# A change to a kernel

A Trainium2 kernel in raw Bass. Each change is traced through the code before it is run; then its result is given, and at the end why.

## The inputs

The reference program's inputs, by name, type and shape:

~~~text
x: float32 [2, 512, 128]
ctx_1024: float32 [2, 77, 128]
mask_Bx1xSxS2_if1: int32 [2, 1, 512, 77]
g_xattn: float32 [4]
g_ffn: float32 [4]
L0_xattn_Wq: float32 [128, 128]
L0_xattn_bq: float32 [128]
L0_xattn_Wo: float32 [128, 128]
L0_xattn_bo: float32 [128]
L0_ffn_w1: float32 [128, 512]
L0_ffn_b1: float32 [512]
L0_ffn_w2: float32 [512, 128]
L0_ffn_b2: float32 [128]
L1_xattn_Wq: float32 [128, 128]
L1_xattn_bq: float32 [128]
L1_xattn_Wk: float32 [128, 8]
L1_xattn_bk: float32 [8]
L1_xattn_Wv: float32 [128, 8]
L1_xattn_bv: float32 [8]
L1_xattn_Wo: float32 [128, 128]
L1_xattn_bo: float32 [128]
L1_ffn_gate_w: float32 [16, 128]
L1_ffn_w_gate_up: float32 [16, 128, 128]
L1_ffn_w_down: float32 [16, 64, 128]
L1_ffn_shared_w_gate: float32 [352, 128]
L1_ffn_shared_w_up: float32 [352, 128]
L1_ffn_shared_w_down: float32 [128, 352]
L1_ffn_shared_gate_w: float32 [1, 128]
L2_xattn_wq: float32 [128, 128]
L2_xattn_bq: float32 [128]
L2_xattn_wk: float32 [128, 128]
L2_xattn_bk: float32 [128]
L2_xattn_wv: float32 [128, 128]
L2_xattn_bv: float32 [128]
L2_xattn_wo: float32 [128, 128]
L2_xattn_bo: float32 [128]
L2_ffn_router_w: float32 [32, 128]
L2_ffn_router_b: float32 [32]
L2_ffn_weights1: float32 [32, 128, 32]
L2_ffn_bias1: float32 [32, 32]
L2_ffn_weights2: float32 [32, 32, 128]
L2_ffn_bias2: float32 [32, 128]
L3_xattn_Wq: float32 [128, 128]
L3_xattn_Wk: float32 [128, 128]
L3_xattn_Wv: float32 [128, 128]
L3_xattn_gru_wi: float32 [384, 128]
L3_xattn_gru_wh: float32 [384, 128]
L3_xattn_gru_bi: float32 [384]
L3_xattn_gru_bh: float32 [384]
L3_xattn_slot_norm_w: float32 [128]
L3_xattn_input_norm_w: float32 [128]
L3_ffn_rhs: float32 [128, 128]
~~~

## The kernel

This version passes the check below. Parts that the changes do not touch are left out, as marked.

~~~python
from contextlib import ExitStack
import numpy as np
import concourse.bass as bass
from concourse import mybir
ALU = mybir.AluOpType
ACT = mybir.ActivationFunctionType
AX = mybir.AxisListType
F32 = mybir.dt.float32
F32R = mybir.dt.float32r
BF16 = mybir.dt.bfloat16
I32 = mybir.dt.int32
P = 128
B = 2
S = 512
D = 128
T = S // P
# ... lines 17 to 39 left out
ROUND = 1.5 * 2.0 ** 23
# ... lines 41 to 59 left out
    at, out = 0, {}
# ... lines 61 to 83 left out
SHARED = len(SHC)
# ... lines 85 to 88 left out
        self.key, self.us, self.after = key, us, after
        self.engine, self.phase, self.half, self.args = key[0], key[1], key[2], key[3:]
        self.later, self.left, self.end = 0.0, us, None
def all_steps():
    steps = {}
    def chain(b):
        def step(phase, *args, after=(), then=None, **takes):
            previous = list(after)
            for engine, us in takes.items():
                key = engine, phase, b, *args
                steps[key] = Step(key, us, previous + (then or {}).get(engine, []))
                previous = [key]
# ... lines 101 to 107 left out
def prepare_steps(step):
    at = of(PREPARATION)
    step("keys_in", 0, pe=0.3, act=0.3, dve=1.66, pool=1.7)
    step("mask_parts", dve=0.9)
    step("masks", after=[at("dve", "mask_parts")], pe=0.87, act=0.96)
    for layer in range(3):
        before = [at("dve", "values_in", layer - 1)] if layer else [at("dve", "keys_in", 0)]
        step("values_in", layer, then={"dve": before}, pe=1.4, dve=1.25)
    for layer in (1, 2):
        step("keys_in", layer, after=[at("pe", "keys_in", layer - 1)], then={"dve": [at("dve", "keys_in", layer - 1)]},
             pe=0.3, act=0.33, dve=1.22, pool=1.7)
    step("out_bias", act=0.1)
    step("out_bias", pe=0.67)
    step("out_bias", after=[at("act", "out_bias"), at("pe", "out_bias")], dve=1.7)
    step("slots_in", 0, act=2.0, dve=2.6)
    step("slots_in", 1, after=[at("dve", "slots_in", 0)], pe=0.25, act=0.3)
    step("slots_in", 2, after=[at("act", "slots_in", 1)], pe=0.55, act=0.55)
    step("slots_in", 2, dve=1.13)
    step("slots_in", 3, after=[at("act", "slots_in", 2)], pe=2.8, act=1.0)
    step("slots_in", 3, after=[at("pe", "slots_in", 3)], dve=0.3)
    step("slots_in", 4, after=[at("dve", "slots_in", 2)], pe=0.55, act=0.45)
    step("slots_in", 4, after=[at("pe", "slots_in", 4)], dve=0.2)
def half_steps(b, step):
    at, prepared = of(b), of(PREPARATION)
    def in_order(engine, phase, *args):
        return [at(engine, phase, *args[:-1], args[-1] - 1)] if args[-1] else []
    def norm(stage, after=()):
        for h in range(2):
            step("norm", stage, h, after=list(after) + in_order("dve", "norm", stage, h),
                 then={"pool": in_order("pool", "norm", stage, h)}, dve=0.62, pool=0.9)
        if stage < 7:
# ... lines 139 to 147 stand in the diff
        step(phase, c, after=after + in_order("pe", phase, c), pe=0.9 if c else 1.12,
             **({"act": 0.5} if (phase, c) == ("down2", chunks - 1) else {}))
    def attention(stage, layer):
        bias(stage)
        turn(stage)
        step("query", layer, after=[at("act", "turn", stage)], then={"act": [prepared("act", "keys_in", 0)]},
             pe=0.86, act=0.58, dve=0.65)
        for t in range(T):
            ready = [at("act", "query", layer), prepared("dve", "keys_in", layer)]
            if not layer:
                ready.append(prepared("dve", "mask_parts"))
            step("maxima", layer, t, after=ready + in_order("pe", "maxima", layer, t),
                 then={"dve": in_order("dve", "maxima", layer, t)}, pe=0.25 if layer else 0.88, dve=1.53)
        step("max_rows", layer, after=[at("dve", "maxima", layer, T - 1)], pe=0.45, act=0.5)
        for j in range(NJ):
            ready = [at("act", "max_rows", layer), at("dve", "query", layer), prepared("pool", "keys_in", layer)]
            if not layer:
                ready.append(prepared("act", "masks"))
            step("scores", layer, j, after=ready + in_order("pe", "scores", layer, j), pe=0.95 if layer else 1.95, act=1.95)
        for j in range(NJ):
            evicted = {"act": 0.5} if j == NJ - 1 else {}
            for phase, made in (("sums", 0), ("values", layer)):
                step(phase, layer, j, after=[at("act", "scores", layer, j), prepared("dve", "values_in", made)]
                     + in_order("pe", phase, layer, j), pe=0.86, **evicted)
        step("sum_rows", layer, after=[at("act", "sums", layer, NJ - 1)], pe=0.44, dve=0.92)
        step("spread", layer, after=[at("dve", "sum_rows", layer)], then={"dve": [at("act", "values", layer, NJ - 1)]},
             pe=0.44, dve=0.6)
        step("project", stage, layer, after=[at("dve", "spread", layer)], then={"dve": [at("pool", "bias", stage)]},
             pe=0.88, dve=0.65)
        norm(stage + 1, [at("dve", "project", stage, layer)])
    norm(0)
    attention(0, 0)
    bias(1)
    turn(1)
    for m in range(C0):
        step("hidden0", m, after=[at("act", "turn", 1)] + in_order("pe", "hidden0", m), pe=0.86,
             **{"act" if m % 2 else "dve": 0.62})
        down("down0", m, C0, [at("act" if m % 2 else "dve", "hidden0", m)])
    step("back", 1, after=[at("pe", "down0", C0 - 1), at("pool", "bias", 1)], dve=0.65)
    norm(2, [at("dve", "back", 1)])
    attention(2, 1)
    turn(3)
    step("gates1", after=[at("act", "turn", 3)], pe=0.92, dve=3.0, act=0.2)
    step("weights_turn", after=[at("act", "gates1")], dve=1.97, pe=0.43, act=0.5)
    for k in range(PIECES):
        step("gate", k, after=[at("act", "turn", 3)] + in_order("pe", "gate", k),
             then={"act": in_order("act", "gate", k) + ([at("dve", "up", k - 2)] if k > 1 else [])}, pe=0.86, act=0.5)
        step("up", k, after=[at("act", "turn", 3)] + in_order("pe", "up", k),
             then={"dve": in_order("dve", "up", k) + [at("act", "gate", k)]}, pe=0.86, dve=0.6)
# ... lines 197 to 199 left out
    for c in range(C1):
        step("weigh", c, after=[at("act", "weights_turn"), prepared("act", "slots_in", 0)] + in_order("pe", "weigh", c),
             then={"dve": [at("dve", "up", SHARED + c)]}, pe=0.22, dve=0.6)
        down("down1", c, C1, [at("dve", "weigh", c)])
    step("back", 3, after=[at("pe", "down1", C1 - 1)], dve=0.65)
    norm(4, [at("dve", "back_shared"), at("dve", "back", 3)])
    attention(4, 2)
    turn(5)
    step("router", after=[at("act", "turn", 5)], pe=0.92, dve=1.74)
    step("choice_turn", after=[at("dve", "router")], pe=0.43, act=0.5, dve=0.33)
    for c in range(C2):
        step("hidden2", c, after=[at("act", "turn", 5)] + in_order("pe", "hidden2", c), pe=0.86)
# ... lines 212 to 216 left out
    norm(6, [at("dve", "back", 5)])
    step("slot_rows", after=[at("pe", "down2", C2)], pool=0.4)
    for it in range(ITERS):
        new = [at("dve", "gru_end", it - 1) if it else at("dve", "norm_end", 6, 1)]
        step("square", it, after=new, act=1.1, pool=1.2)
        step("slots_turn", it, after=new, pe=0.44, act=0.5)
        step("slot_products", it, after=[at("act", "slots_turn", it), prepared("dve", "slots_in", 3)],
             then={"dve": [at("pool", "square", it)]}, pe=0.92, dve=0.39)
        step("slot_scores", it, after=[at("dve", "slot_products", it)], then={"act": [at("pool", "slot_rows")]},
             pe=0.44, dve=0.6, act=0.6)
        for i in range(3):
            reader = "act" if i < 2 else "dve"
            step("hidden", it, i, after=[at("act", "slots_turn", it), prepared("act", "slots_in", 4)]
                 + in_order("pe", "hidden", it, i), then={"act": in_order("act", "hidden", it, i)}, pe=0.89,
                 **{reader: 0.54 if i < 2 else 0.6})
        step("slot_inverse", it, after=[at("act", "slot_scores", it), prepared("act", "slots_in", 3)], dve=0.5)
        for t in range(T):
            step("gru", it, t, after=[at("dve", "slot_inverse", it)] + in_order("pe", "gru", it, t),
# ... lines 235 to 242 stand in the diff
    step("quantised", after=[at("dve", "turn", 7), prepared("dve", "slots_in", 4)], pe=0.25, dve=1.83)
def schedule():
    steps = all_steps()
    for b, tenths in LATER.items():
# ... lines 247 to 256 left out
    banks = BankTurn()
    drained, fillers, tiled = {}, {}, "whole"
# ... lines 259 to 276 left out
        _, at, st = best
# ... lines 278 to 313 left out
        bank = self.deal([("idle", None)], drained)[0][0][1]
# ... lines 315 to 317 left out
        for name, bank in dealt:
# ... lines 319 to 323 left out
def units_of(phase, b, args):
    if phase == "keys_in":
        return [(("k", *args), "act")]
    if phase == "values_in":
        return [(("v", *args, j), "dve") for j in range(NJ)]
    if phase == "masks":
        return [(("mask_t", i), "act") for i in range(B)]
    if phase == "slots_in":
        return [[], [(("pn_t",), "act")], [(("kproj",), "act"), (("vproj",), "act")],
# ... lines 333 to 339 stand in the diff
        return [(("p", args[0], b, args[1], g), "act") for g in range(LANES)]
    if phase in OF_CHUNKS:
        return [((OF_CHUNKS[phase], args[0], b), "act")] if args[1] == 0 else []
    if phase == "hidden0":
# ... lines 344 to 354 left out
    if phase == "gru":
        return [(("u", args[0], b, args[1]), "dve")]
    one = {"query": ("q", "dve"), "max_rows": ("max_t", "act"), "sum_rows": ("sum_t", "dve"), "spread": ("inv", "dve"),
           "out_bias": ("obias", "dve"), "gates1": ("gates1", "dve"), "weights_turn": ("comb_t", "act"),
# ... lines 359 to 378 left out
class Banks:
    def __init__(self, psum, filled, drained):
        self.psum, self.filled, self.drained = psum, filled, drained
        self.bank_of, self.before, self.filled_at, self.drained_at = {}, {}, {}, {}
        for phase, b, args in ORDERS["pe"]:
# ... lines 384 to 395 left out
    def bank(self, *name):
        return self.psum[:, self.bank_of[name], :]
    def full(self, *name):
        return self.filled, self.filled_at[name]
    def emptied(self, *name):
        return self.drained_at[name]
# ... lines 402 to 405 left out
def program(nc, a, out):
    with ExitStack() as ctx:
        def sb(name, shape, dt=F32):
            return ctx.enter_context(nc.sbuf_tensor(name, shape, dt))
# ... lines 410 to 444 left out
        def half(name):
            lo, hi = halves_at[name]
            return halves[:, lo:hi]
        ident = const("ident")
# ... lines 449 to 454 stand in the diff
        mask_t = sb("mask_t", [CTX, B, S], BF16)
        gain = sb("gain", [P, 8])
        gbias = sb("gbias", [P, 4, D])
        k_t = sb("k_t", [P, 3, B, CTX])
# ... lines 459 to 483 left out
        mv = sb("mv", [P, B, T, 2])
        nw = sb("nw", [P, B, 3, T])
        xn = sb("xn", [P, B, T, D])
        xn_t = sb("xn_t", [P, B, S])
# ... lines 488 to 495 left out
        wide = sb("wide", [P, B, max(C1 + len(SHC), LANES * NJ), S])
# ... lines 497 to 505 left out
        slots = xn
        pv_t, sum_t = q_u, xn_t
        lhs_q = nothot_t
# ... lines 509 to 516 left out
        tr, tz, nn, kept = by_tile(wide[:, :, 7, :]), by_tile(wide[:, :, 8, :]), by_tile(xn_t), by_tile(q_u)
# ... lines 518 to 525 left out
        drained = {"act": sem("bank_drained_by_act"), "dve": sem("bank_drained_by_dve")}
# ... lines 527 to 529 left out
        dve_step = sem("dve_step")
        pool_step = sem("pool_step")
        act_step = sem("act_step")
# ... lines 533 to 543 left out
        def per_half(name):
            return [sem(f"{name}_{b}") for b in range(B)]
        var_ready = per_half("var_ready")
        xn_rstd_ready = per_half("xn_rstd_ready")
        xn_ready = per_half("xn_ready")
        q_hi_ready = per_half("q_hi_ready")
        rinv_ready = per_half("rinv_ready")
        bias_added = per_half("bias_added")
        gap_ready = per_half("gap_ready")
        second_ready = per_half("second_ready")
        comb_ready = per_half("comb_ready")
        hot_ready = per_half("hot_ready")
        nothot_ready = per_half("nothot_ready")
        sq_ready = per_half("sq_ready")
        rstd_ready = per_half("rstd_ready")
        nmax_ready = per_half("nmax_ready")
        vw_ready = per_half("vw_ready")
        slot_rows_ready = per_half("slot_rows_ready")
# ... lines 562 to 567 stand in the diff
        stored = sem("stored")
        banks = Banks(psum, filled, drained)
        BIASED = {0: 0, 1: 1, 2: 2, 4: 3}
        GAIN_OF = [0, 4, 1, 5, 2, 6, 3, 7]
        block = ctx.enter_context(nc.Block())
        @block.sync
        def _(sp):
# ... lines 575 to 604 left out
            for b in range(B):
                sp.wait_ge(*banks.full("out", 1, b))
# ... lines 607 to 617 left out
        def _(pool):
            G = nc.gpsimd
            steps = [0]
            def link(ins):
                steps[0] += 1
                ins.then_inc(pool_step, 1)
                pool.wait_ge(pool_step, steps[0])
            def norm(b, stage, h):
                tiles = slice(2 * h, 2 * h + 2)
                pool.wait_ge(var_ready[b], 2 * stage + h + 1)
                link(G.tensor_scalar(nw[:, b, 0, tiles], mv[:, b, tiles, 1], LN_EPS, None, ALU.add))
                G.tensor_tensor(nw[:, b, 2, tiles], nw[:, b, 0, tiles], minus_half[:, tiles], ALU.pow)\
                 .then_inc(xn_rstd_ready[b], 1)
            def bias(b, stage):
                if stage == 0:
                    pool.wait_ge(*banks.emptied("obias", PREPARATION))
                pool.wait_ge(xn_ready[b], T * (stage + 1))
                G.tensor_tensor(x[:, b, :, :], x[:, b, :, :],
                                gbias[:, BIASED[stage]:BIASED[stage] + 1, :].broadcast_to([P, T, D]),
                                ALU.add).then_inc(bias_added[b], 1)
            def keys_in(b, layer):
                pool.wait_ge(k_parts, layer + 1)
                spread_keys(G, layer, k_lo, keys_lo, keys_lo_ready)
            def slot_rows(b):
                pool.wait_ge(*banks.full("y", 5, b))
                G.memset(ex[:, b, :], RMS_EPS).then_inc(slot_rows_ready[b], 1)
            def square(b, it):
                pool.wait_ge(sq_ready[b], it + 1)
# ... lines 646 to 652 stand in the diff
            G.memset(minus_half[:, :], -0.5)
            G.memset(keys_hi[:, :, :, GK:GKP].bitcast(F32), 0.0)
            G.memset(keys_lo[:, :, :, GK:GKP].bitcast(F32), 0.0)
            G.memset(minus_max[:, GK:GKP].bitcast(F32), 0.0)
            G.memset(vproj[:, :, CTX:KEYS], 0.0)
            G.memset(ctx_4[:, :, GK:GKP], 0.0)
            G.memset(mx[:, :, :, :], 0.0).then_inc(consts_made, 1)
# ... lines 660 to 666 stand in the diff
        def _(pe):
            def start_unit(*name):
                if banks.reused(*name):
                    pe.wait_ge(*banks.free(*name))
                return banks.bank(*name)
# ... lines 672 to 679 left out
            def keys_in(b, layer):
# ... lines 681 to 685 left out
            def values_in(b, layer):
# ... lines 687 to 695 left out
            def out_bias(b):
# ... lines 697 to 703 left out
            def masks(b):
# ... lines 705 to 710 left out
            def slots_in(b, i):
# ... lines 712 to 744 left out
            def turn(b, stage):
# ... lines 746 to 748 left out
                for t in range(T):
                    pe.wait_ge(xn_ready[b], T * stage + t + 1)
                    last = nc.tensor.transpose(bk[:, t * P:(t + 1) * P], (y if stage == 7 else xn)[:, b, t, :], ident)
                last.then_inc(filled, 1)
            def query(b, layer):
                bk = start_unit("q", layer, b)
                pe.wait_ge(*banks.emptied("xn_t", 2 * layer, b))
                mm(bk, w(f"attn{layer}", "wq")[:, 0:D], xn_t[:, b, :]).then_inc(filled, 1)
# ... lines 757 to 849 left out
            def hidden0(b, m):
                bk = start_unit("h0", b, m)
                if m == 0:
                    pe.wait_ge(loaded["ffn0"], 16)
                    pe.wait_ge(*banks.emptied("xn_t", 1, b))
                mm(bk, w("ffn0", "w1")[:, m * P:(m + 1) * P], xn_t[:, b, :]).then_inc(filled, 1)
            def down0(b, m):
                add_chunk(partial(m, "out", 1, b), w("ffn0", "w2"), m, P, "h0", m, b, m == C0 - 1)
            def gates1(b):
                bk = start_unit("gates1", b)
                pe.wait_ge(loaded["ffn1"], 16)
                pe.wait_ge(*banks.emptied("xn_t", 3, b))
# ... lines 862 to 865 left out
            def first_product(name, shared_weights, weights, b, k):
                bk = start_unit(name, b, k)
                if k == 0:
                    pe.wait_ge(loaded["ffn1"], 16)
                    pe.wait_ge(*banks.emptied("xn_t", 3, b))
# ... lines 871 to 894 left out
            def router(b):
                bk = start_unit("router", b)
                pe.wait_ge(loaded["ffn2"], 16)
                pe.wait_ge(*banks.emptied("xn_t", 5, b))
# ... lines 899 to 907 left out
            def hidden2(b, c):
                bk = start_unit("h2", b, c)
                if c == 0:
                    pe.wait_ge(loaded["ffn2"], 16)
                    pe.wait_ge(*banks.emptied("xn_t", 5, b))
                mm(bk, w("ffn2", "w1")[:, c * P:(c + 1) * P], xn_t[:, b, :], stop=False)
# ... lines 914 to 923 left out
            def slots_turn(b, it):
                bk = start_unit("slots_t", it, b)
                for t in range(T):
                    if it == 0:
                        pe.wait_ge(xn_ready[b], T * 6 + t + 1)
                    elif t == 0:
                        pe.wait_ge(slots_ready[b], it)
                    last = nc.tensor.transpose(bk[:, t * P:(t + 1) * P], slots[:, b, t, :], ident)
# ... lines 932 to 954 left out
            def gru(b, it, t):
                bk = start_unit("u", it, b, t)
                if t == 0:
                    if it == 0:
                        pe.wait_ge(slot_rows_ready[b], 1)
                    pe.wait_ge(vw_ready[b], it + 1)
                mm(bk[:, 0:UPDATE], ex[0:KEYS, b, t * P:(t + 1) * P], vw_s[0:KEYS, b, :]).then_inc(filled, 1)
# ... lines 962 to 968 stand in the diff
            mine = {"keys_in": keys_in, "values_in": values_in, "out_bias": out_bias, "masks": masks, "slots_in": slots_in,
                    "turn": turn, "query": query, "maxima": maxima, "max_rows": max_rows, "scores": scores, "sums": sums, "values": values,
                    "sum_rows": sum_rows, "spread": spread, "project": project, "hidden0": hidden0, "down0": down0,
                    "gates1": gates1, "gate": gate, "up": up, "weights_turn": weights_turn,
                    "weigh": weigh, "down_shared": down_shared, "down1": down1, "router": router, "choice_turn": choice_turn, "hidden2": hidden2, "choose": choose,
                    "down2": down2, "slots_turn": slots_turn, "hidden": hidden, "slot_products": slot_products,
                    "slot_scores": slot_scores, "gru": gru, "quantised": quantised}
# ... lines 976 to 978 left out
            for phase, b, args in ORDERS["pe"]:
                if ("pe", phase, b, *args) in IDLE_FILLERS:
                    keep_warm(*IDLE_FILLERS["pe", phase, b, *args])
                mine[phase](b, *args)
        @block.scalar
        def _(act):
            A = nc.scalar
            steps = [0]
            def link(ins):
                steps[0] += 1
                ins.then_inc(act_step, 1)
                act.wait_ge(act_step, steps[0])
            def empty(dst, fn, name, rows_=P, cols_=512, **kw):
                act.wait_ge(*banks.full(*name))
                A.activation(dst, banks.bank(*name)[0:rows_, 0:cols_], fn, **kw).then_inc(drained["act"], 1)
            def keys_out(layer):
                act.wait_ge(*banks.full("k", layer))
                A.activation(k_t[:, layer, :, :].rearrange("p b k -> p (b k)"), banks.bank("k", layer)[:, 0:B * CTX],
                             ACT.Identity, bias=col(f"bk{layer}")).then_inc(drained["act"], 1)
            def round_(name, dst):
                lo, hi = rounded_at[name]
                A.activation(dst[:, :], rounded_in[:, lo:hi], ACT.Copy).then_inc(rounded_ready, 1)
            def keys_in(b, layer):
# ... lines 1002 to 1004 left out
            def masks(b):
                for i in range(B):
                    empty(mask_t[:, i, :], ACT.Copy, ("mask_t", i), CTX)
            def out_bias(b):
                act.wait_ge(loaded["rows"], 16)
                A.activation(gain[:, :], row("g"), ACT.Tanh).then_inc(gain_ready, 1)
            def slots_in(b, i):
                if i == 0:
                    act.wait_ge(loaded["rounded"], 16)
                    round_("sel1", sel1)
                    for i in range(2):
                        last = A.activation(gate_bias[:, i:i + 1], col("bi", i), ACT.Identity, bias=col("bh", i))
                    last.then_inc(gate_bias_ready, 1)
                    act.wait_ge(loaded["ctx_rows"], 16)
                    for i in range(B):
                        last = A.activation(pn[:, i, :], ctx_rows[:, i, :], ACT.Square, accum_out=p_ss[:, i:i + 1])
                    last.then_inc(p_ss_ready, 1)
                elif i == 1:
                    empty(pn_t[:, :], ACT.Copy, ("pn_t",), cols_=B * CTX, scale=col("w_in"))
                elif i == 2:
                    empty(kproj[:, :], ACT.Copy, ("kproj",), cols_=B * CTX)
                    act.wait_ge(consts_made, 1)
                    act.wait_ge(*banks.full("vproj"))
                    A.activation(vproj[:, :, 0:CTX], banks.bank("vproj")[:, 0:B * CTX].rearrange("p (b k) -> p b k", b=B),
                                 ACT.Copy).then_inc(drained["act"], 1)
                elif i == 3:
                    for i in range(B):
                        empty(vw[0:KEYS, i, 0:3 * D], ACT.Copy, ("vw", i), KEYS, 3 * D)
                else:
                    empty(rscale_b[:, :], ACT.Copy, ("rscale",), cols_=D)
                    empty(hidden_bias[:, :], ACT.Copy, ("hb",), cols_=D, scale=0.5)
# ... lines 1036 to 1041 stand in the diff
                 .then_inc(q_hi_ready[b], 1)
            def max_rows(b, layer):
                empty(mx_t[:, b, :], ACT.Copy, ("max_t", layer, b))
            def scores(b, layer, j):
                for g in range(LANES):
                    empty(wide[:, b, LANES * j + g, :], ACT.Exp, ("p", layer, b, j, g), scale=DH ** -0.5)
            def sums(b, layer, j):
                if j == NJ - 1:
                    empty(sum_t[:, b, :], ACT.Copy, ("sum", layer, b))
            def values(b, layer, j):
                empty(pv_t[:, b, :], ACT.Copy, ("pv", layer, b))
            def hidden0(b, m):
                if m % 2:
                    empty(wide[:, b, m, :], ACT.Relu, ("h0", b, m), bias=col("b1", m))
            def gates1(b):
                act.wait_ge(gap_ready[b], 1)
                A.activation(route_s[:, b, 4, :], route_s[:, b, 3, :], ACT.Exp)
                A.activation(route_s[:, b, 7, :], lg[:, b, :, E1], ACT.Tanh, scale=0.5).then_inc(second_ready[b], 1)
            def gate(b, k):
# ... lines 1061 to 1063 left out
                empty(act_s[k % 2][0:r, b, :], ACT.Silu, ("gate", b, k), r)
            def weights_turn(b):
                act.wait_ge(zeros_made, 1)
                empty(comb_t[0:2 * E1, b, :], ACT.Copy, ("comb_t", b), 2 * E1)
            def choice_turn(b):
                empty(hot_t[:, b, :], ACT.Copy, ("hot_t", b), E2)
            def choose(b, c):
                if c % 2:
                    empty(wide[:, b, c, :], ACT.Relu, ("h2", b, c), bias=col("bias1", c))
            def down2(b, c):
                empty(expert_out[:, b, :], ACT.Relu, ("y", 5, b))
            def square(b, it):
                if it == 0:
                    act.wait_ge(*banks.full("y", 5, b))
                    act.wait_ge(xn_ready[b], T * 7)
                else:
                    act.wait_ge(slots_ready[b], it)
                for t in range(T):
                    last = A.activation(sq[:, b, t, :], slots[:, b, t, :], ACT.Square, accum_out=nw[:, b, 1, t:t + 1])
                last.then_inc(sq_ready[b], 1)
            def slots_turn(b, it):
                empty(slots_t[:, b, :], ACT.Copy, ("slots_t", it, b))
            def slot_scores(b, it):
# ... lines 1087 to 1089 left out
                A.activation(ex[0:CTX, b, :], banks.bank("s", it, b)[0:CTX, :], ACT.Exp, bias=nmax[0:CTX, b, 0:1],
                             accum_out=nmax[0:CTX, b, 1:2]).then_inc(drained["act"], 1)
            def hidden(b, it, i):
                act.wait_ge(*banks.full("hidden", it, b, i))
                A.activation(gates_h[:, b, :, i * D:(i + 1) * D],
                             banks.bank("hidden", it, b, i).rearrange("p (t d) -> p t d", t=T), ACT.Copy)\
                 .then_inc(drained["act"], 1)
            def gru_r(b, it):
                act.wait_ge(*banks.emptied("u", it, b, T - 1))
                A.activation(tr[:, b, :, :], gates[:, b, :, 0:D], ACT.Tanh, scale=0.5).then_inc(r_ready[b], 1)
            def gru_z(b, it):
                link(A.activation(tz[:, b, :, :], gates[:, b, :, D:2 * D], ACT.Tanh, scale=0.5))
                A.activation(tz[:, b, :, :], tz[:, b, :, :], ACT.Identity, bias=half_col[:, :], scale=0.5)\
                 .then_inc(z_ready[b], 1)
# ... lines 1104 to 1110 stand in the diff
                    "hidden": hidden, "gru_r": gru_r, "gru_z": gru_z, "gru_end": gru_end}
            for phase, b, args in ORDERS["act"]:
                mine[phase](b, *args)
        @block.vector
        def _(dve):
            V = nc.vector
            steps = [0]
            def link(ins):
                steps[0] += 1
                ins.then_inc(dve_step, 1)
                dve.wait_ge(dve_step, steps[0])
            def norm(b, stage, h):
# ... lines 1123 to 1125 left out
                for t in tiles:
                    last = V.bn_stats(stats[:, b, t, :], x[:, b, t, :])
                link(last)
                for t in tiles:
                    last = V.bn_aggr(mv[:, b, t, :], stats[:, b, t, :])
# ... lines 1131 to 1153 stand in the diff
                return tile.rearrange("p t d -> p (t d)")
            def add_out(b, stage):
                dve.wait_ge(*banks.full("out", stage, b))
                if stage in BIASED:
                    dve.wait_ge(bias_added[b], BIASED[stage] + 1)
                g = GAIN_OF[stage]
                V.scalar_tensor_tensor(flat(x[:, b, :, :]), banks.bank("out", stage, b), gain[:, g:g + 1],
                                       flat(x[:, b, :, :]), ALU.mult, ALU.add).then_inc(drained["dve"], 1)
                dve.wait_ge(*banks.emptied("out", stage, b))
            def keys_in(b, layer):
# ... lines 1164 to 1169 left out
                V.tensor_tensor(k_lo[:, layer, :, :], k_t[:, layer, :, :], k_hi[:, layer, :, :].bitcast(F32),
                                ALU.subtract).then_inc(k_parts, 1)
# ... lines 1172 to 1176 left out
            def mask_parts(b):
# ... lines 1178 to 1182 left out
            def out_bias(b):
# ... lines 1184 to 1189 left out
                dve.wait_ge(*banks.full("obias", PREPARATION))
                for i, stage in enumerate((0, 2, 4)):
                    g, at_ = GAIN_OF[stage], BIASED[stage]
                    last = V.scalar_tensor_tensor(gbias[:, at_, :], banks.bank("obias", PREPARATION)[:, i * D:(i + 1) * D],
                                                  gain[:, g:g + 1], gbias[:, at_, :], ALU.mult, ALU.add)
                last.then_inc(drained["dve"], 1)
            def values_in(b, layer):
# ... lines 1197 to 1201 left out
                for j in range(NJ):
                    dve.wait_ge(*banks.full("v", layer, j))
# ... lines 1204 to 1209 left out
            def slots_in(b, i):
# ... lines 1211 to 1223 left out
                elif i == 2:
# ... lines 1225 to 1229 left out
                    V.tensor_scalar(rq[:, :], rq[:, :], ROUND, 127.0, ALU.subtract, ALU.min).then_inc(rq_ready, 1)
                elif i == 3:
                    dve.wait_ge(*banks.full("kq"))
                    V.tensor_scalar(kq[:, :], banks.bank("kq")[:, 0:B * CTX], col("w_slot"), D ** -0.5, ALU.mult,
                                    ALU.mult).then_inc(drained["dve"], 1)
                elif i == 4:
                    dve.wait_ge(*banks.full("rq_t"))
                    V.tensor_scalar(rhs_q[:, :], banks.bank("rq_t")[:, 0:D], -127.0, None, ALU.max)\
                     .then_inc(drained["dve"], 1)
            def query(b, layer):
                dve.wait_ge(q_hi_ready[b], layer + 1)
                V.scalar_tensor_tensor(q_lo[:, b, :], banks.bank("q", layer, b), col(f"bq{layer}"),
                                       q_hi[:, b, :].bitcast(F32), ALU.add, ALU.subtract).then_inc(drained["dve"], 1)
            def maxima(b, layer, t):
                if layer == 0 and t == 0:
                    dve.wait_ge(consts_made, 1)
                for g in range(LANES):
                    dve.wait_ge(*banks.full("max", layer, b, t, g))
# ... lines 1248 to 1250 left out
            def sum_rows(b, layer):
                dve.wait_ge(*banks.full("sum_t", layer, b))
# ... lines 1253 to 1258 left out
            def spread(b, layer):
                dve.wait_ge(*banks.emptied("pv", layer, b))
                dve.wait_ge(*banks.full("inv", layer, b))
# ... lines 1262 to 1265 left out
            def hidden0(b, m):
                if m % 2 == 0:
                    dve.wait_ge(*banks.full("h0", b, m))
# ... lines 1269 to 1278 left out
            def gates1(b):
                rev = const("rev16").unsqueeze(1).broadcast_to([P, T, E1])
                dve.wait_ge(*banks.full("gates1", b))
# ... lines 1282 to 1291 left out
                V.tensor_tensor(gap, second, top, ALU.subtract).then_inc(gap_ready[b], 1)
# ... lines 1293 to 1307 left out
            def up(b, k):
                r, at_ = (SHC[k][1], C1 + k) if k < SHARED else (P, k - SHARED)
                dve.wait_ge(*banks.emptied("gate", b, k))
                dve.wait_ge(*banks.full("up", b, k))
                V.tensor_tensor(wide[0:r, b, at_, :], act_s[k % 2][0:r, b, :], banks.bank("up", b, k)[0:r, :], ALU.mult)\
                 .then_inc(drained["dve"], 1)
            def weigh(b, c):
                dve.wait_ge(*banks.emptied("up", b, SHARED + c))
                dve.wait_ge(*banks.full("e_w", b, c))
# ... lines 1317 to 1326 left out
            def back_shared(b):
                dve.wait_ge(*banks.full("s_out", b))
# ... lines 1329 to 1333 left out
            def router(b):
                rev = const("rev32").unsqueeze(1).broadcast_to([P, T, E2])
                dve.wait_ge(*banks.full("router", b))
                V.tensor_tensor(lg[:, b, :, :], banks.bank("router", b)[:, 0:T * E2].rearrange("p (t e) -> p t e", t=T),
                                row("router_b").unsqueeze(1).broadcast_to([P, T, E2]), ALU.add)\
# ... lines 1339 to 1342 left out
            def choice_turn(b):
                dve.wait_ge(zeros_made, 1)
                dve.wait_ge(*banks.emptied("hot_t", b))
                V.tensor_scalar(nothot_t[0:E2, b, :], hot_t[:, b, :], 1.0, -MASKED, ALU.subtract, ALU.mult)\
                 .then_inc(nothot_ready[b], 1)
            def choose(b, c):
                if c % 2 == 0:
                    dve.wait_ge(*banks.full("h2", b, c))
                    V.tensor_scalar(wide[:, b, c, :], banks.bank("h2", b, c), col("bias1", c), 0.0, ALU.add, ALU.max)\
                     .then_inc(drained["dve"], 1)
            def slot_products(b, it):
                dve.wait_ge(*banks.full("st", it, b))
                dve.wait_ge(rstd_ready[b], it + 1)
                V.tensor_tensor(products[:, b, :, :],
                                banks.bank("st", it, b)[:, 0:T * CTX].rearrange("p (t k) -> p t k", t=T),
                                nw[:, b, 2, :].unsqueeze(2).broadcast_to([P, T, CTX]), ALU.mult).then_inc(drained["dve"], 1)
            def slot_scores(b, it):
                dve.wait_ge(*banks.full("s", it, b))
                V.tensor_reduce(nmax[0:CTX, b, 0:1], banks.bank("s", it, b)[0:CTX, :], AX.X, ALU.max, negate=True)\
                 .then_inc(nmax_ready[b], 1)
            def hidden(b, it, i):
                if it == 0:
                    dve.wait_ge(*banks.emptied("hb"))
                dve.wait_ge(*banks.full("hidden", it, b, i))
                V.scalar_tensor_tensor(gates_h[:, b, :, 2 * D:3 * D],
                                       banks.bank("hidden", it, b, i).rearrange("p (t d) -> p t d", t=T), 0.5,
                                       hidden_bias[:, :].unsqueeze(1).broadcast_to([P, T, D]), ALU.mult, ALU.add)\
                 .then_inc(drained["dve"], 1)
            def slot_inverse(b, it):
# ... lines 1372 to 1377 left out
            def gru(b, it, t):
                u = banks.bank("u", it, b, t)
                inverse = route_s[:, b, 1, t:t + 1]
# ... lines 1381 to 1383 left out
                dve.wait_ge(*banks.full("u", it, b, t))
                link(V.reciprocal(inverse, u[:, 3 * D:3 * D + 1]))
                V.scalar_tensor_tensor(gates[:, b, t, :], u[:, 0:3 * D], inverse, gates_h[:, b, t, :], ALU.mult, ALU.add)\
                 .then_inc(drained["dve"], 1)
            def gru_r(b, it):
                dve.wait_ge(r_ready[b], it + 1)
# ... lines 1390 to 1400 stand in the diff
            def slots_back(b):
                dve.wait_ge(slots_ready[b], ITERS)
                g = GAIN_OF[6]
# ... lines 1404 to 1413 stand in the diff
                dve.wait_ge(*banks.full("out", 7, b))
                for t in range(T):
                    last = V.scalar_tensor_tensor(xn[:, b, t, :], banks.bank("out", 7, b)[:, t * P:(t + 1) * P],
                                                  route_s[:, b, 3, t:t + 1], rscale_b[:, :], ALU.mult, ALU.mult)
                last.then_inc(drained["dve"], 1)
# ... lines 1419 to 1431 stand in the diff
            for phase, b, args in ORDERS["dve"]:
                mine[phase](b, *args)
def _constants():
    part = np.arange(P)
# ... lines 1436 to 1457 left out
def _side_by_side(m, n=P):
    k = -(-m.shape[0] // n)
    full = np.zeros((k * n,) + m.shape[1:], m.dtype)
    full[:m.shape[0]] = m
    return full.reshape(k, n, -1).transpose(1, 0, 2).reshape(n, -1)
def _layout(i):
# ... lines 1464 to 1466 left out
    def grouped(m, rest=0.0):
        m = filled(m, GROUPS * VALUES).reshape(m.shape[:-1] + (GROUPS, VALUES))
        m = np.concatenate([m, np.full(m.shape[:-1] + (2 * G3,), rest, m.dtype)], -1)
# ... lines 1470 to 1511 left out
~~~

## The check

Each version is built for the chip and then run in the instruction-level simulator with its race detector on. The run must end, and the outputs must be finite and agree with the reference within bounds. A version can fail by a data race, a semaphore race, a deadlock, NaN or inf, wrong values, a read of memory that it has not written, or a refusal by the build. The simulator fills memory that was never written with NaN and refuses most reads of bytes that still belong to an earlier tile. The race detector takes semaphore waits and drains, with what follows from them, as order. Queue order serves between TensorE's matmuls and transposes, except in the row-tile case below; on another engine it does not order a compute instruction's write after an earlier compute instruction's read, whatever the distance. It also counts as data races, when nothing orders them, two engines on one PSUM bank and 32-partition quadrant, reads included; two matmuls from different row tiles of one tiling mode into one bank and quadrant; and two Pool instructions in which different Q7 cores both read or both write the same 16 partitions, the cores being counted from each operand's start partition. A wait on an engine's compute instruction covers its earlier compute instructions. Most reads of SBUF or PSUM bytes last written under another tensor's name are refused, padding included.

## Change 1, to the kernel above

~~~diff
--- before.py
+++ after.py
@@ -139,9 +139,13 @@
             for h in range(2):
                 step("norm_end", stage, h, after=[at("pool", "norm", stage, h)] + in_order("dve", "norm_end", stage, h), dve=0.51)
         else:
-            step("norm_end", stage, 1, after=[at("pool", "norm", stage, 1)], dve=3.87)
+            step("norm_end", stage, 1, after=[at("pool", "norm", stage, 1)], dve=0.1)
+            step("scaled", after=[at("dve", "norm_end", stage, 1)], act=1.0, dve=2.1)
     def turn(stage):
-        step("turn", stage, after=[at("dve", "norm_end", stage, 1)], pe=0.44, **{"act" if stage < 7 else "dve": 0.55})
+        if stage < 7:
+            step("turn", stage, after=[at("dve", "norm_end", stage, 1)], pe=0.44, act=0.55)
+        else:
+            step("turn", stage, after=[at("dve", "scaled")], pe=0.44, act=0.55, dve=0.25)
     def bias(stage):
         step("bias", stage, after=[at("dve", "norm_end", stage, 1), prepared("dve", "out_bias")], pool=1.2)
     def down(phase, c, chunks, after):
@@ -235,8 +239,8 @@
                  then={"dve": [at("act", "hidden", it, 1), at("dve", "hidden", it, 2)] + in_order("dve", "gru", it, t)},
                  pe=0.65, dve=0.69)
         step("gru_r", it, after=[at("dve", "gru", it, T - 1)], act=0.53, dve=1.3)
-        step("gru_z", it, after=[at("dve", "gru", it, T - 1)], act=1.23, dve=0.6)
-        step("gru_end", it, after=[at("dve", "gru_r", it)], then={"dve": [at("dve", "gru_z", it)]}, act=0.53, dve=1.3)
+        step("gru_z", it, after=[at("dve", "gru", it, T - 1)], act=1.23, pool=1.27)
+        step("gru_end", it, after=[at("dve", "gru_r", it)], then={"dve": [at("pool", "gru_z", it)]}, act=0.53, dve=1.3)
     step("slots_back", after=[at("dve", "gru_end", ITERS - 1)], dve=0.65)
     norm(7, [at("dve", "slots_back")])
     turn(7)
@@ -333,7 +337,7 @@
                 [(("kq",), "dve"), (("vw", 0), "act"), (("vw", 1), "act")],
                 [(("rq_t",), "dve"), (("rscale",), "act"), (("hb",), "act")]][args[0]]
     if phase == "turn":
-        return [(("xn_t", args[0], b), "dve" if args[0] == 7 else "act")]
+        return [(("xn_t", args[0], b), "act")]
     if phase == "maxima":
         return [(("max", args[0], b, args[1], g), "dve") for g in range(LANES)]
     if phase == "scores":
@@ -449,6 +453,7 @@
         ident16, sel2 = half("ident16"), half("sel2")
         key_of = half("key_of")[0:CTX, :]
         half_col = sb("half_col", [P, 1])
+        round_col = sb("round_col", [P, 1])
         zeros16 = sb("zeros16", [P, P], BF16)
         sel1 = sb("sel1", [P, C1 * P], F32R)
         mask_b16 = sb("mask_b16", [P, B, T, CTX], BF16)
@@ -562,6 +567,10 @@
         r_ready = per_half("r_ready")
         n_in_ready = per_half("n_in_ready")
         z_ready = per_half("z_ready")
+        kept_ready = per_half("kept_ready")
+        centre_ready = per_half("centre_ready")
+        scaled_ready = per_half("scaled_ready")
+        lhs_ready = per_half("lhs_ready")
         n_ready = per_half("n_ready")
         slots_ready = per_half("slots_ready")
         x_final = per_half("x_final")
@@ -646,7 +655,11 @@
                 link(G.tensor_scalar(nw[:, b, 0, :], nw[:, b, 1, :], 1.0 / D, RMS_EPS, ALU.mult, ALU.add))
                 G.tensor_tensor(nw[:, b, 2, :], nw[:, b, 0, :], minus_half[:, :], ALU.pow)\
                  .then_inc(rstd_ready[b], 1)
+            def gru_z(b, it):
+                pool.wait_ge(z_ready[b], it + 1)
+                G.tensor_tensor(kept[:, b, :, :], tz[:, b, :, :], slots[:, b, :, :], ALU.mult).then_inc(kept_ready[b], 1)
             G.memset(half_col[:, :], 0.5)
+            G.memset(round_col[:, :], -ROUND)
             G.memset(zeros16[:, :], 0.0)
             G.memset(nmax[:, :, 2:3], 1.0)
             G.memset(vw[:, :, 3 * D:UPDATE], 1.0)
@@ -660,7 +673,7 @@
             G.memset(comb_t[:, :, :].bitcast(F32), 0.0)
             G.memset(nothot_t[:, :, :], 0.0).then_inc(zeros_made, 1)
             pool.wait_ge(consts_made, 1)
-            mine = {"norm": norm, "bias": bias, "keys_in": keys_in, "square": square, "slot_rows": slot_rows}
+            mine = {"norm": norm, "bias": bias, "keys_in": keys_in, "square": square, "slot_rows": slot_rows, "gru_z": gru_z}
             for phase, b, args in ORDERS["pool"]:
                 mine[phase](b, *args)
         @block.tensor
@@ -962,7 +975,7 @@
             def quantised(b):
                 bk = start_unit("out", 7, b)
                 pe.wait_ge(*banks.emptied("rq_t"))
-                pe.wait_ge(*banks.emptied("xn_t", 7, b))
+                pe.wait_ge(lhs_ready[b], 1)
                 for t in range(T):
                     last = mm(bk[:, t * P:(t + 1) * P], lhs_q[:, b, t * P:(t + 1) * P], rhs_q[:, :])
                 last.then_inc(filled, 1)
@@ -1036,6 +1049,14 @@
             def turn(b, stage):
                 if stage < 7:
                     empty(xn_t[:, b, :], ACT.Copy, ("xn_t", stage, b))
+                else:
+                    empty(lhs_q[:, b, :], ACT.Identity, ("xn_t", 7, b), bias=round_col[:, :])
+            def scaled(b):
+                act.wait_ge(centre_ready[b], 1)
+                for t in range(T):
+                    last = A.activation(xn[:, b, t, :], x[:, b, t, :], ACT.Identity, bias=nw[:, b, 0, t:t + 1],
+                                        scale=nw[:, b, 2, t:t + 1])
+                last.then_inc(scaled_ready[b], 1)
             def query(b, layer):
                 act.wait_ge(*banks.full("q", layer, b))
                 A.activation(q_hi[:, b, :], banks.bank("q", layer, b), ACT.Identity, bias=col(f"bq{layer}"))\
@@ -1104,7 +1125,7 @@
             def gru_end(b, it):
                 act.wait_ge(n_in_ready[b], it + 1)
                 A.activation(nn[:, b, :, :], tr[:, b, :, :], ACT.Tanh).then_inc(n_ready[b], 1)
-            mine = {"keys_in": keys_in, "masks": masks, "out_bias": out_bias, "slots_in": slots_in, "turn": turn,
+            mine = {"keys_in": keys_in, "masks": masks, "out_bias": out_bias, "slots_in": slots_in, "turn": turn, "scaled": scaled,
                     "query": query, "max_rows": max_rows, "scores": scores, "sums": sums, "values": values,
                     "hidden0": hidden0, "gates1": gates1, "gate": gate, "weights_turn": weights_turn, "choice_turn": choice_turn,
                     "choose": choose, "down2": down2, "square": square, "slots_turn": slots_turn, "slot_scores": slot_scores,
@@ -1131,23 +1152,22 @@
                 last.then_inc(var_ready[b], 1)
             def norm_end(b, stage, h):
                 dve.wait_ge(xn_rstd_ready[b], 2 * stage + h + 1)
-                for t in range(2 * h, 2 * h + 2) if stage < 7 else range(T):
-                    last = V.tensor_scalar(xn[:, b, t, :], x[:, b, t, :], mv[:, b, t, 0:1], nw[:, b, 2, t:t + 1],
-                                           ALU.subtract, ALU.mult)
-                    if stage < 7:
-                        last.then_inc(xn_ready[b], 1)
-                if stage < 7:
+                if stage == 7:
+                    V.scalar_tensor_tensor(nw[:, b, 0, :], mv[:, b, :, 0], -1.0, nw[:, b, 2, :], ALU.mult, ALU.mult)\
+                     .then_inc(centre_ready[b], 1)
                     return
-                link(last)
+                for t in range(2 * h, 2 * h + 2):
+                    V.tensor_scalar(xn[:, b, t, :], x[:, b, t, :], mv[:, b, t, 0:1], nw[:, b, 2, t:t + 1],
+                                    ALU.subtract, ALU.mult).then_inc(xn_ready[b], 1)
+            def scaled(b):
+                dve.wait_ge(scaled_ready[b], 1)
                 amax, scale, inverse = (route_s[:, b, i, :] for i in (2, 3, 4))
                 link(V.tensor_reduce(amax, xn[:, b, :, :], AX.X, ALU.max, apply_absolute_value=True))
                 link(V.tensor_scalar(scale, amax, 1e-12, 1.0 / 127.0, ALU.max, ALU.mult))
                 link(V.reciprocal(inverse, scale))
                 for t in range(T):
-                    last = V.tensor_scalar(y[:, b, t, :], xn[:, b, t, :], inverse[:, t:t + 1], ROUND, ALU.mult, ALU.add)
-                link(last)
-                V.tensor_scalar(y[:, b, :, :], y[:, b, :, :], ROUND, 127.0, ALU.subtract, ALU.min)\
-                 .then_inc(xn_ready[b], T)
+                    V.tensor_scalar(y[:, b, t, :], xn[:, b, t, :], inverse[:, t:t + 1], ROUND, ALU.mult, ALU.add)\
+                     .then_inc(xn_ready[b], 1)
             def lane_heads(g):
                 return slice(g * LANE, (g + 1) * LANE, DH)
             def flat(tile):
@@ -1390,11 +1410,10 @@
                 link(V.tensor_tensor(tr[:, b, :, :], tr[:, b, :, :], gates_h[:, b, :, 2 * D:3 * D], ALU.mult))
                 V.tensor_tensor(tr[:, b, :, :], tr[:, b, :, :], gates[:, b, :, 2 * D:3 * D], ALU.add)\
                  .then_inc(n_in_ready[b], 1)
-            def gru_z(b, it):
-                dve.wait_ge(z_ready[b], it + 1)
-                V.tensor_tensor(kept[:, b, :, :], tz[:, b, :, :], slots[:, b, :, :], ALU.mult)
             def gru_end(b, it):
                 dve.wait_ge(n_ready[b], it + 1)
+                dve.wait_ge(kept_ready[b], it + 1)
+                dve.wait_ge(z_ready[b], it + 1)
                 link(V.scalar_tensor_tensor(nn[:, b, :, :], tz[:, b, :, :], 1.0, nn[:, b, :, :], ALU.subtract, ALU.mult))
                 V.tensor_tensor(slots[:, b, :, :], kept[:, b, :, :], nn[:, b, :, :], ALU.subtract)\
                  .then_inc(slots_ready[b], 1)
@@ -1404,10 +1423,8 @@
                 link(V.scalar_tensor_tensor(flat(x[:, b, :, :]), flat(slots[:, b, :, :]), gain[:, g:g + 1],
                                             flat(x[:, b, :, :]), ALU.mult, ALU.add))
             def turn(b, stage):
-                if stage == 7:
-                    dve.wait_ge(*banks.full("xn_t", 7, b))
-                    V.tensor_scalar(lhs_q[:, b, :], banks.bank("xn_t", 7, b), -127.0, None, ALU.max)\
-                     .then_inc(drained["dve"], 1)
+                dve.wait_ge(*banks.emptied("xn_t", 7, b))
+                V.tensor_scalar(lhs_q[:, b, :], lhs_q[:, b, :], -127.0, 127.0, ALU.max, ALU.min).then_inc(lhs_ready[b], 1)
             def quantised(b):
                 g = GAIN_OF[7]
                 dve.wait_ge(*banks.emptied("rscale"))
@@ -1419,13 +1436,13 @@
                 dve.wait_ge(*banks.emptied("out", 7, b))
                 V.scalar_tensor_tensor(flat(x[:, b, :, :]), flat(xn[:, b, :, :]), gain[:, g:g + 1],
                                        flat(x[:, b, :, :]), ALU.mult, ALU.add).then_inc(x_final[b], 1)
-            mine = {"norm": norm, "norm_end": norm_end, "keys_in": keys_in, "mask_parts": mask_parts, "values_in": values_in,
+            mine = {"norm": norm, "norm_end": norm_end, "scaled": scaled, "keys_in": keys_in, "mask_parts": mask_parts, "values_in": values_in,
                     "out_bias": out_bias, "slots_in": slots_in, "query": query, "maxima": maxima, "sum_rows": sum_rows, "spread": spread,
                     "project": project,
                     "hidden0": hidden0, "back": back, "gates1": gates1, "weights_turn": weights_turn,
                     "back_shared": back_shared, "up": up, "weigh": weigh, "router": router, "choice_turn": choice_turn,
                     "choose": choose, "slot_products": slot_products, "slot_scores": slot_scores, "hidden": hidden,
-                    "slot_inverse": slot_inverse, "gru": gru, "gru_r": gru_r, "gru_z": gru_z, "gru_end": gru_end,
+                    "slot_inverse": slot_inverse, "gru": gru, "gru_r": gru_r, "gru_end": gru_end,
                     "slots_back": slots_back,
                     "turn": turn, "quantised": quantised}
             V.memset(idle_t, 0.0).then_inc(idle_made, 1)
~~~

### Trace

1. Hunks in order.
 - Schedule: stage-7 `norm_end` shrinks to 0.1 and a step `scaled` (act 1.0, dve 2.1) follows; `turn` 7 becomes pe, act, dve.
 - Schedule: `gru_z` goes act 1.23 then pool 1.27, and `gru_end` on dve depends on the pool step.
 - `units_of("turn")`: the drainer of `xn_t` 7 becomes act.
 - New SBUF `round_col`; new per-half semaphores `kept_ready`, `centre_ready`, `scaled_ready`, `lhs_ready`.
 - Pool: `gru_z` writes `kept`; a memset of `round_col`.
 - PE `quantised` waits `lhs_ready`.
 - ACT: `turn` 7 writes `lhs_q`, `scaled` writes `xn`.
 - DVE: `norm_end` 7 writes `nw[:, b, 0, :]`; `scaled` writes `route_s` and `y`; `gru_z` is removed; `gru_end` gains two waits; `turn` clamps `lhs_q` in place.

2. `norm_end(b, 7, 1)` waits `xn_rstd_ready[b]` at 2*7+1+1 = 16. Two increments per stage over eight stages give exactly 16, so both Pool halves have landed. It overwrites `nw[:, b, 0, :]`, which Pool's pow read as input; that pow carries the increment, so the write follows the read. `mv` came from `bn_aggr`, whose `var_ready` increment Pool waited on, so the DVE read of it is ordered through Pool. The two tensor inputs and the output are [P, T], SBUF, partition 0. Legal.

3. ACT `scaled` waits `centre_ready[b]` 1. Does it see `x`? `slots_back` writes `x` with `link`, and DVE issued it earlier. Does it see `nw[:, b, 2, t]`? Pool wrote it and DVE waited for it, so it follows. Bias is -mean*rstd and scale is rstd: x*rstd - mean*rstd, the same value as before apart from rounding. The Trainium skill's "ScalarE: Activation LUTs" allows both as per-partition pointers.

4. ACT now writes `xn`, which is `slots`. Old readers: `slots_back` on DVE (linked), Pool `gru_z` (through `kept_ready`, waited in `gru_end`), PE `slots_turn` of the last iteration, and ACT `square`. PE's transposes reach ACT through `filled`, and onward results feed DVE's `gru`. `square`'s reads reach DVE through `sq_ready` and `rstd_ready`. All but `slots_back`, which follows it and is linked, precede the `gru_end` that precedes `centre_ready`. Ordered.

5. DVE `scaled` waits `scaled_ready[b]` 1, reduces `xn` with `link`, and links both small operations. It then writes `y` for t = 0..3, one `xn_ready` increment each. Seven earlier stages gave 28; these take it to 29, 30, 31, 32. PE `turn` 7 waits 4*7+t+1 = 29, 30, 31, 32 before transposing tile t. Counts agree, and a single engine increments in its order.

6. Does the value survive? `y` now leaves as ROUND + q, about 12582912 + q, an exact fp32 integer. The old code stored that same intermediate in `y`, so the tensor can hold it. PE transposes it as fp32. ACT adds `round_col` = -ROUND in one fused multiply-add and gets q exactly. q lies near ±127; an integer of this size is exact even in bf16. DVE then applies max -127 and min 127. Same clamp as before in another order.

7. `round_col`: Pool writes it before the memset carrying `consts_made`. ACT waits `consts_made` in `slots_in` 2, and any stage-7 norm passes through Pool again. It is written before the read. Space grows by one small column.

8. `lhs_q` is `nothot_t`. ACT's write in `turn` 7 follows `banks.full("xn_t", 7, b)`, a PE increment covering the earlier `choose` reads; the DVE writer of `choice_turn` was waited by PE through `nothot_ready`. DVE waits `banks.emptied("xn_t", 7, b)`, now an ACT count, before its in-place operation. PE waits `lhs_ready[b]` 1. `units_of` agrees with `empty`, which increments `drained["act"]`. DVE no longer touches that bank. The DVE `turn` is reached only for stage 7, since lower stages create pe and act keys only.

9. Pool `gru_z`, it = 0: `z_ready[b]` 1 comes from ACT's second `tz` operation. `slots` was written by DVE before the `gru` operations that ACT waited on, provided ACT did wait. `kept` (`q_u`) was last used in layer-2 attention, far upstream. Middle and last trips: `kept` of it-1 was read by `gru_end` it-1, before `u` of this trip. The next write of `slots` is behind `kept_ready[b]` >= it+1. Partitions start at 0 throughout, so each Q7 core keeps its own 16. No PSUM operand.

10. Does DVE `gru_end` lose anything from the removed block? The removed `dve.wait_ge(z_ready[b], it + 1)` reappears in `gru_end` before `tz` is read, and `kept_ready` covers Pool's read of `slots` and write of `kept`. Closed.

11. The proviso of step 9: ACT `gru_z` has no wait of its own on `gates`. Only `gru_r` holds `act.wait_ge(*banks.emptied("u", it, b, T - 1))`. So ACT must issue `gru_r` first. Both steps depend on `at("dve", "gru", it, T - 1)`, with no edge between them. If the scheduler ranks by remaining path, the old figures were `gru_r` 0.53+1.3+0.53+1.3 = 3.66 against `gru_z` 1.23+0.6+1.3 = 3.13. The new ones are 3.66 against 1.23+1.27+1.3 = 3.80. A pure path ranking would swap them and leave `gates` read unordered. `gru_r` has three cross-engine hops and `gru_z` two, so a hop cost of 0.14 or more keeps the old order. The scheduler's choice and any hop cost stand in left-out lines, so this stays open and no fault is shown.

12. Deadlock? Every new wait has a matching schedule edge: act `gru_z` before pool `gru_z`, pool `gru_z` before dve `gru_end`, act `scaled` between dve `norm_end` and dve `scaled`, pe `turn` before act `turn`, act `turn` before dve `turn`, dve `turn` before pe `quantised`. Orders that one schedule takes from one acyclic graph, each step placed after its predecessors, cannot cross. The dispatch tables gain `scaled` on ACT and DVE and `gru_z` on Pool; DVE drops `gru_z`, which has no dve key left. Eight more semaphores look small.

13. Tail: DVE `quantised` writes `xn` and `x` after `scaled_ready`, so ACT's reads of `x` and writes of `xn` are behind it.

14. Weighing: every printed access is closed. The riskiest new access is Pool's read of `slots` while DVE later overwrites it, closed by `dve.wait_ge(kept_ready[b], it + 1)`. The remaining doubt is the ACT order of `gru_r` and `gru_z`, which would give a data race if swapped. The forecast is a pass, with that race as the chief alternative.

Verdict before the run: it passes the check (chance of passing: 66 in 100).

### Result

The version failed with a data race.

~~~text
RaceCondition: Single-core race (core 0)
WRITE(wide) without proper synchronization with prior op READ(wide) which is Activation instruction #187, but this WRITE is only synchronized with Activation instructions through #185.
Prior Instruction I-3119 : ACT Activation out=[dt.float32@wide_set+4096:[[12288, 128], [1, 512]]] in=[dt.float32@wide_set+4736:[[12288, 128], [384, 4], [1, 128]], 0, 0.5, 0] func=ActivationFunctionType.Tanh  update:S[act_step]++1
Current Instruction I-4147 : DVE TensorScalarPtr wait:S[dve_step]>=99 out=[dt.float32@wide_set+4608:[[12288, 128], [1, 384]]] in=[dt.float32@psum_set+1024:[[4096, 128], [1, 384]], dt.float32@route_s_set+4:[[64, 128], [1, 1]], dt.float32@wide_set:[[12288, 128], [1, 384]]] op0=AluOpType.mult reverse0=False op1=AluOpType.add reverse1=False apply_transpose=False is_tensor_scalar_addr=False is_scalar_tensor_tensor=True is_tensor_tensor_scan=False negate_second_output=False  update:S[bank_drained_by_dve]++1
~~~

## Trying a fix

Step 11 found it: the READ, #187, is ACT `gru_z`'s first Tanh, `gates` columns D to 2D for half 0; the WRITE is DVE `gru` at tile 0, ordered only through #185. `gru_z` needs its own `emptied("u", it, b, T - 1)` wait, whichever step comes first.

~~~diff
--- before.py
+++ after.py
@@ -1120,4 +1120,5 @@
                 A.activation(tr[:, b, :, :], gates[:, b, :, 0:D], ACT.Tanh, scale=0.5).then_inc(r_ready[b], 1)
             def gru_z(b, it):
+                act.wait_ge(*banks.emptied("u", it, b, T - 1))
                 link(A.activation(tz[:, b, :, :], gates[:, b, :, D:2 * D], ACT.Tanh, scale=0.5))
                 A.activation(tz[:, b, :, :], tz[:, b, :, :], ACT.Identity, bias=half_col[:, :], scale=0.5)\
~~~

The wait puts all four DVE writes of `gates` before the Tanh, and `z_ready` in DVE `gru_end` puts the read before the next trip's writes. It also orders `tz` and, through `z_ready`, Pool's `slots` and `kept`. The schedule already has this edge, so no deadlock is expected, and no count or space changes. The main risk is a fault hidden in the stage-7 rewrite, whose printed accesses close; a pass is likely. Chance of passing: 88 in 100.

The patched version passed the check.

The pass confirms that the missing order on `gates` was the fault and that nothing else in the change fails the check; the patched version was not run on a chip. The patch cures the fault and keeps the whole change; all it gives up is the premature read. An ACT edge from `gru_r` to `gru_z` in the schedule would be another place, but would leave the guard borrowed from the neighbour. So the try's "whichever step comes first" says too much: behind `gru_r`, `gru_z` needs no wait of its own.

## Why change 1 failed

Rule, from the check and message: a write needs order, by waits or drains, after another engine's earlier read of the same bytes. In the passing kernel `gru_r` stood ahead of `gru_z` on ACT, so the wait in `gru_r` held both. That `gru_z` stood ahead after the change follows from the patched version's pass: behind `gru_r` the added wait would change nothing. The scheduler's lines are left out, so the order before the change is inferred from that kernel's pass.

A chip would be harmed: "Trainium Architecture — The Big Picture" calls unsynchronised concurrent access a real hazard, and the early `Tanh` can read `gates` before this trip's writes.

The trace in hindsight. Step 11 reached the place, then dropped it: "this stays open and no fault is shown". It had 3.66 against 3.80, a reversal of the old 3.66 against 3.13. It set against that a hop cost of 0.14 or more that no printed line shows. The printed facts pointed towards failure: `step("gru_r", ...)` and `step("gru_z", ...)` have the same predecessor and no edge between them, the change lengthens `gru_z`'s path and not `gru_r`'s, and `gru_z` printed no wait on `u`.

Step 14 is false in saying "every printed access is closed", since the read of `gates` was not. It also named Pool's read of `slots` as riskiest, though `kept_ready` closes that one, as the step itself says. Step 9's proviso "provided ACT did wait" was the same hole and was passed on. Its own `slots` claim has another support: `slots_turn` and `hidden` already follow the write of `slots`. The recounts of `xn_rstd_ready` (16) and `xn_ready` (29 to 32) hold.

To carry over. When a change alters step costs or edges that order an engine's queue, check that each block has, for what it reads or overwrites, a wait of its own or one that an edge keeps ahead of it. A block guarded only by a neighbour's wait, with no edge between the two, loses its order once they change places.
